# A change to a kernel

A Trainium2 kernel in raw Bass. Each change is traced through the code before it is run; then its result is given, and at the end why.

## The inputs

From the reference program:

~~~python
kernel_name = 'mk_seq_postln_d2_jaxref_r8_0f54eb'
~~~

The reference program's inputs, by name, type and shape:

~~~text
L0_attn_x: float32 [1, 2048, 128]
L0_attn_W_dkv: float32 [128, 32]
L0_attn_W_uk: float32 [32, 512]
L0_attn_W_uv: float32 [32, 512]
L0_attn_W_dq: float32 [128, 64]
L0_attn_W_uq: float32 [64, 512]
L0_attn_W_qr: float32 [64, 256]
L0_attn_W_kr: float32 [128, 32]
L0_attn_W_out: float32 [512, 128]
L0_attn_idx_wq: float32 [128, 256]
L0_attn_idx_wk: float32 [128, 64]
L0_attn_idx_w: float32 [4]
L0_attn_raw_delta: float32 [16]
L0_ffn_w_router: float32 [128, 32]
L0_ffn_w_gate: float32 [32, 128, 128]
L0_ffn_w_up: float32 [32, 128, 128]
L0_ffn_w_down: float32 [32, 128, 128]
L1_attn_gate_W: float32 [1152, 128]
L1_attn_value_W: float32 [128, 128]
L1_attn_gamma: float32 [128]
L1_attn_beta: float32 [128]
L1_ffn_Wg: float32 [8, 128]
L1_ffn_W1: float32 [8, 128, 88]
L1_ffn_W3: float32 [8, 128, 88]
L1_ffn_W2: float32 [8, 88, 128]
L1_ffn_Ws1: float32 [128, 176]
L1_ffn_Ws3: float32 [128, 176]
L1_ffn_Ws2: float32 [176, 128]
~~~

## The kernel

This version passes the check below. Parts that the changes do not touch are left out, as marked.

~~~python
from contextlib import ExitStack
import numpy as np
import concourse.bass as bass
from concourse import mybir
F32 = mybir.dt.float32
BF16 = mybir.dt.bfloat16
F16 = mybir.dt.float16
U32 = mybir.dt.uint32
ALU = mybir.AluOpType
ACT = mybir.ActivationFunctionType
P = 128
L = 2048
D = 128
NT = L // P
CKV, CQ = 32, 64
NH, DH, DR = 8, 64, 32
HALF = DR // 2
NIH = 4
KTS, LW = 96, 64
# ... lines 20 to 22 left out
QB = 16
NB = P // QB
GPB = 4
NG = NB * GPB
WIN = QB + LW
NS = P + WIN
PAD = LW
BIG = 1.0e30
LOW = -3.0e38
E0, C0 = 32, 80
# ... lines 33 to 35 left out
NXB = 4
NEW = 5
ONE_HOT = (1, 2, 3, 4)
KTM = max(ONE_HOT, default=0) + 1
KW = 3 * DR
# ... lines 41 to 47 stand in the diff
FIXED = LW // QB
WARM_TILE, WARM_K, WARM_P, WARM_T = 10, 2, 1, 0
# ... lines 50 to 57 left out
WR = 32
CH = 512
# ... lines 60 to 67 left out
def ring_order(n):
    return sum(1 for m in range(n) if m // NB not in ONE_HOT)
def gathered(o):
    return 64 * (o // RING + (1 if o % RING >= FIXED else 0))
def hot_order(n):
    return sum(1 for m in range(n) if m // NB in ONE_HOT)
# ... lines 74 to 76 left out
def hot_tiles(n):
    return sum(key_tiles(m) for m in range(n) if m // NB in ONE_HOT)
def chunk_base(t):
    return sum(chunks_of(u) for u in range(t))
N0, N1 = -2 * NB, NT * NB + 2 * NB + 3
STAGES = {"add": (1, 0, 1), "norm_scale": (2, 0, 1), "normalize": (3, 0, 1), "x1_t": (5, 1, 2), "x1_copy": (6, 1, 2),
          "router": (7, 1, 2), "route": (8, 1, 2), "gate_exp": (9, 1, 2), "cumulate": (9, 1, 2), "count": (10, 1, 2),
          "place": (10, 0, 2)}
WARM_TAIL = {1: 3, 2: 3, 3: 3, 4: 3, 5: 3, 6: 3, 8: 2, 9: 2, 10: 1, 12: 1, 14: 2, 15: 1}
def stage_step(stage, t):
    step, last_but_one, last = STAGES[stage]
    return NB * (t + 2) + step - (last if t == NT - 1 else last_but_one if t == NT - 2 else 0)
TILE_AT = {stage: {stage_step(stage, t): t for t in range(NT)} for stage in STAGES}
# ... lines 90 to 96 left out
        at = [TOP_STEPS if t == 1 else (c + 1) * TOP_STEPS // (nxt + 1) for c in range(nxt)]
# ... lines 98 to 146 left out
C_ID = 0
# ... lines 148 to 155 left out
C_ONES = C_RS + HALF
# ... lines 157 to 162 left out
    row = np.arange(P)
# ... lines 164 to 193 left out
def program(nc, dram, out):
    with ExitStack() as ctx:
        def sb(name, shape, dt=F32):
            return ctx.enter_context(nc.sbuf_tensor(name, shape, dt))
        def sem(name):
            return ctx.enter_context(nc.semaphore(name))
# ... lines 200 to 207 left out
        ident = cst[:, C_ID:C_ID + P]
        ones = cst[:, C_ONES:C_ONES + P]
# ... lines 210 to 226 left out
        w_q = sb("w_q", [CQ, 2 * NH * DR])
        w_vo = sb("w_vo", [2 * CKV, NH // 2, D])
        w_i = sb("w_i", [P, NIH])
        w_router = sb("w_router", [P, E0])
        kiT = sb("kiT", [P, L])
        qiT = sb("qiT", [P, 2, L])
        cq_region = sb("cq_region", [P, L])
        cqT = cq_region[0:CQ, :]
        klocT = sb("klocT", [P, PAD + L])
# ... lines 236 to 240 left out
        at = 2 * NG * P - NT * (DR + CKV) - NT * P
# ... lines 242 to 255 left out
        Q = sb("Q", [P, 2, P, NH])
        KT = sb("KT", [P, 2, GPB, P])
        S = sb("S", [P, 2, NS])
# ... lines 259 to 261 left out
        ot_region = sb("ot_region", [P, 2 * NB * QB * NH])
# ... lines 263 to 270 left out
        x1 = sb("x1", [P, 4, D])
        x1T = sb("x1T", [P, P])
# ... lines 273 to 278 left out
        ohsum = sb("ohsum", [P, E0])
        rjunk = sb("rjunk", [P, E0])
        gm = sb("gm", [P, NT])
        slot_in = sb("slot_in", [P, NT], U32)
# ... lines 283 to 289 stand in the diff
        key_part = [v.bitcast(BF16).rearrange("p (t n) -> p t n", t=KTM) for v in
                    (kmu_flat[:, 0:parts], kmu_flat[:, parts:2 * parts], zrow[:, 0:parts])]
        rank_t = zrow[:, parts:parts + NSEL]
        key_rest = zrow[:, parts + NSEL:parts + NSEL + KTM * (DR + CKV)].rearrange("p (t n) -> p t n", t=KTM)
# ... lines 294 to 309 left out
        at = (NHB + 2) * D + E1
        spread_f = cq_region[0:WR, at:at + (NHB - 1) * P // 2]
        ident_f = cq_region[:, at + (NHB - 1) * P // 2:at + (NHB - 1) * P // 2 + P // 2]
        psK = ctx.enter_context(nc.psum_tensor("psK", [P, CH], F32))
        psX = ctx.enter_context(nc.psum_tensor("psX", [P, CH], F32))
        psS = [ctx.enter_context(nc.psum_tensor(f"psS{i}", [P, CH], F32)) for i in range(2)]
        psP = ctx.enter_context(nc.psum_tensor("psP", [P, CH], F32))
        psI = [ctx.enter_context(nc.psum_tensor(f"psI{i}", [P, CH], F32)) for i in range(2)]
        psM = ctx.enter_context(nc.psum_tensor("psM", [P, CH], F32))
        PX = psX[:, 0:P]
# ... lines 320 to 335 stand in the diff
                             dram[w][EG * k:EG * (k + 1)].rearrange("e h f -> h e f")).then_inc(s_we[k % NEW], 16)
        def rotary_angles(eng, link, tmp, tables):
# ... lines 338 to 354 left out
        ring_block = [n for n in range(NT * NB) if n // NB not in ONE_HOT]
        hot_block = [n for n in range(NT * NB) if n // NB in ONE_HOT]
# ... lines 357 to 386 left out
        with nc.Block() as block:
            @block.sync
            def _(sp):
# ... lines 390 to 430 left out
                        sp.wait_ge(s["oh"], hot_tiles(n - 1 if b >= 1 else NB * ONE_HOT[m // NB - 1] + NB - 1))
# ... lines 432 to 436 left out
                for t in range(NT):
                    if t in ONE_HOT:
# ... lines 439 to 445 stand in the diff
                        src = bass.AP(val_rows_h, 4 * QB * CKV, [[CKV, WIN], [QB * CKV, NB - 4], [1, CKV]])
                        sp.dma_start(V[:, 0, 4:, :], src).then_inc(s["v_ld"], 16)
# ... lines 448 to 454 left out
                    if t + 1 in ONE_HOT:
                        o = ONE_HOT.index(t + 1)
                        sp.wait_ge(s["idx_ready"], t + 2)
# ... lines 458 to 478 stand in the diff
            @block.gpsimd
            def _(pool):
# ... lines 481 to 495 left out
                for t in range(NT):
                    if t not in ONE_HOT:
                        pool.wait_ge(s["idx_ready"], t + 1)
                        for g in range(FIXED * GPB if t == 0 else 0, NG):
# ... lines 500 to 506 left out
                                pool.wait_ge(s["kv_mm"], 2)
# ... lines 508 to 514 stand in the diff
                                ring[o % RING][:, g % GPB, DR:], None, key_rows,
                                bass.IndirectOffsetOnAxis(ap=idx[:, t, g:g + 1], axis=0),
                            ).then_inc(s_g[o % RING], 16)
# ... lines 518 to 525 left out
            def _(pe):
                warm_w = cst[:, C_TRI:C_TRI + P // 2].bitcast(BF16)
                warm_x = cst[:, C_TRI:C_TRI + P].bitcast(BF16)[:, None, :].to_broadcast([P, 2, 2 * P])
                def keep_warm(ps, count):
                    for _ in range(count):
                        pe.matmul(ps[:, :].rearrange("p (a n) -> p a n", a=2), warm_w, warm_x, start=True, stop=True,
                                  skip_group_check=True)
                def index_pair(t, u):
                    c, pair = u // 2, u % 2
                    w = min(CH, keys_of(t) - CH * c)
                    m = 2 * chunk_base(t) + u
                    if m == 0:
                        pe.wait_ge(s["kproj_cp"], 4)
                    else:
# ... lines 540 to 547 stand in the diff
                    for i, (lhs, rows) in enumerate(((w_idxk[:, :], P), (w_idxq[:, 0:P], P), (w_idxq[:, P:2 * P], P),
# ... lines 549 to 556 left out
                for h in range(2):
                    for i in range(8):
                        t = 8 * h + i
                        mm = pe.matmul([psS[0], psM][h][:, 64 * i:64 * i + 64], xT[:, P * t:P * (t + 1)], w_kv[:, :],
                                       start=True, stop=True, skip_group_check=True)
# ... lines 562 to 568 stand in the diff
                pe.wait_ge(s["ld_late"], 16 * 7)
                for h in range(NH):
                    mm = pe.matmul(psP[0:CQ, CKV * h:CKV * (h + 1)], w_uqT[:, h, :], w_ukT[:, h, :],
                                   start=True, stop=True, skip_group_check=True)
                mm.then_inc(s["w_mm"], 1)
                for j in range(2):
                    pe.wait_ge(s["w_cp"], 1 + j)
                    for h in range(4):
                        at = CKV * (h % 2)
                        mm = pe.matmul(psP[at:at + CKV, D * (h // 2):D * (h // 2 + 1)], w_uvT[:, 4 * j + h, :],
                                       w_out[:, 4 * j + h, :], start=True, stop=True, skip_group_check=True)
                    mm.then_inc(s["w_mm"], 1)
                def q_project(t):
                    if t == 0:
                        pe.wait_ge(s["w_cp"], 3)
                        pe.wait_ge(s["kproj_cp"], 4 * CHUNKS)
                        pe.wait_ge(s["lat_row"], 4)
# ... lines 586 to 593 stand in the diff
                        pe.wait_ge(s["qf_a"], 3 * (t + 1))
                    else:
# ... lines 596 to 607 stand in the diff
                        pe.wait_ge(s["lT_cp"], NT // 4)
                    keep_warm(psK, WARM_TILE if b == 2 else WARM_K)
# ... lines 610 to 616 stand in the diff
                    pe.wait_ge(s["kb"], 7)
                    for kt in range(kts):
                        o = hot_tiles(n) + kt
                        pe.wait_ge(s["oh"], o + 1)
                        for part in range(3):
# ... lines 622 to 633 stand in the diff
                                 ident[0:NSEL, 0:NSEL]).then_inc(s["w_mm"], 1)
                def scores(n):
                    t, b = divmod(n, NB)
                    if n >= 2:
                        pe.wait_ge(s["s_min"], n - 1)
                    if n >= 2 and (n - 2) // NB in ONE_HOT:
                        pe.wait_ge(s["vs_cp"], hot_order(n - 2) + 1)
                    if b == 1 and t >= 2:
# ... lines 642 to 648 stand in the diff
                        values_transpose(n)
                    ps = psS[n % 2]
                    qb = Q[:, t % 2, QB * b:QB * (b + 1), :].rearrange("p q h -> p (q h)")
                    for j in range(GPB):
# ... lines 653 to 660 stand in the diff
                    if n >= 2:
                        pe.wait_ge(s["o_cp"], n - 1)
                    if n // NB not in ONE_HOT:
                        keep_warm(psP, WARM_P if n + LAG_T < NT * NB else WARM_T)
# ... lines 665 to 671 stand in the diff
                    pe.wait_ge(s["v_ld"], 16 * (5 + t))
                    if n >= 1:
                        pe.wait_ge(s["o_cp"], n)
                    o = psP[0:CKV, 2 * P:3 * P]
                    pe.matmul(o, V[:, t % 2, b, :], PT[0:WIN, n % 2, P:2 * P], start=True, stop=False,
                              skip_group_check=True)
                    if t in ONE_HOT:
                        pe.wait_ge(s["vs_cp"], hot_order(n) + 1)
                    for j in range(GPB):
                        rows = vs[hot_order(n) % NVS][:, j, :] if t in ONE_HOT \
                            else ring[ring_order(n) % RING][:, j, 2 * DR:]
# ... lines 683 to 689 stand in the diff
                        pe.wait_ge(s["bn"], 3 * t)
# ... lines 691 to 725 stand in the diff
                                pe.wait_ge(s["lrot"], 2)
# ... lines 727 to 729 left out
                                pe.wait_ge(s["lT_cp"], i - 1)
# ... lines 731 to 766 stand in the diff
                        if c == 0 and t >= 2:
                            act.wait_ge(s["topk"], TOP_STEPS * (t - 1))
                        act.wait_ge(s["i_relu"], 2 * m + 1)
                        act.activation(SC[:, t % 2, CH * c:CH * c + w], R[:, (m // 2) % 2, 0, 0:w], ACT.Copy,
                                       scale=w_i[:, 0:1]).then_inc(s["i_first"], 1)
# ... lines 772 to 811 left out
                def q_softplus(t):
                    act.wait_ge(s["q_chain"], 5 * t + 1)
# ... lines 814 to 820 stand in the diff
                    act.wait_ge(s["q_e"], 2 * t + 1)
                    act.activation(qe[:, :, :, :], qe[:, :, :, :], ACT.Ln, bias=1.0).then_inc(s["q_e"], 1)
                def q_copies(t):
                    act.wait_ge(s["q_chain"], 5 * (t + 1))
                    act.activation(QF[:, :, DR:DR + HALF], QF[:, :, HALF:DR], ACT.Copy).then_inc(s["qf_a"], 1)
# ... lines 826 to 834 stand in the diff
                    act.wait_ge(s["s_min"], n + 1)
# ... lines 836 to 842 stand in the diff
                    act.wait_ge(s["orec"], n + 1)
                    pr = PR[:, n % 4, 0:NS]
                    act.activation(pr, pr, ACT.Copy, scale=rinv[:, n % 2:n % 2 + 1]).then_inc(s["p_nrm"], 1)
# ... lines 846 to 862 stand in the diff
                                   ).then_inc(s["vs_cp"], 1)
                def rank_copy():
                    act.wait_ge(s["w_mm"], 4)
                    act.wait_ge(s["zslots"], 64)
# ... lines 867 to 881 stand in the diff
                    copied.then_inc(s["o_cp"], 1)
                def norm_scale(t):
                    act.wait_ge(s["bn"], 3 * t + 3)
                    act.activation(lnv[:, 0, 0:1], mv[:, 0, 1:2], ACT.Ln,
                                   bias=cst[:, C_EPS:C_EPS + 1]).then_inc(s["ln_a"], 1)
                    act.wait_ge(s["ln_a"], 2 * t + 1)
                    act.activation(lnv[:, 1, 0:1], lnv[:, 0, 0:1], ACT.Exp, scale=-0.5).then_inc(s["ln_a"], 1)
# ... lines 889 to 895 stand in the diff
                    act.activation(rex[:, :], rlog[:, :], ACT.Exp, bias=rsm[:, 0:1],
                                   accum_out=rsm[:, 1:2]).then_inc(s["lg_e"], 1)
                for n in range(N0, N1):
                    st, b = divmod(n, NB)
# ... lines 900 to 905 left out
                    if 0 <= n - LAG_T < NT * NB:
                        p_copy(n - LAG_T)
                    if 0 <= n - LAG_W < NT * NB:
                        o_copy(n - LAG_W)
# ... lines 910 to 916 stand in the diff
                        for i in range(NT // 4):
                            act.wait_ge(s["lT"], 4 * i + 4)
                            act.activation(klocT[2 * DR:, PAD + CH * i:PAD + CH * (i + 1)], [psK, psP][i % 2][2 * DR:, :],
# ... lines 920 to 937 left out
            def _(dve):
# ... lines 939 to 954 left out
                    dve.tensor_tensor(dst, dst, cst[:, m:m + P], ALU.add).then_inc(s["im"], 1)
# ... lines 956 to 966 left out
                            dve.tensor_copy(idx_half[ONE_HOT.index(t)], idxf[:, :]).then_inc(s["topk"], 1)
# ... lines 968 to 970 left out
                        dve.sem_inc(s["idx_ready"], 1)
# ... lines 972 to 1025 left out
                for i, (a, b, op) in enumerate(((m1, m2, ALU.subtract), (m2, m1, ALU.add))):
                    link(dve.tensor_tensor(rtmp[:, 0, :, :], a, ck, ALU.mult))
                    link(dve.tensor_tensor(rtmp[:, 1, :, :], b, sk, ALU.mult))
                    dve.tensor_tensor(lrow[:, :, 3 * DR + HALF * i:3 * DR + HALF * (i + 1)], rtmp[:, 0, :, :],
# ... lines 1030 to 1036 stand in the diff
                                      30.0, None, ALU.min).then_inc(s["q_chain"], 1)
                def q_products(t):
                    dve.wait_ge(s["q_e"], 2 * t + 2)
# ... lines 1040 to 1045 left out
                    dve.tensor_tensor(qt[:, :, :, :], mu.to_broadcast([P, 4, NH * 2, HALF]),
                                      rot[:, 0:4, t, None, :].to_broadcast([P, 4, NH * 2, HALF]),
                                      ALU.mult).then_inc(s["q_chain"], 1)
# ... lines 1049 to 1055 stand in the diff
                    dve.tensor_tensor(to[:, :, :, 0:HALF], tc[:, :, :, 0, :], ts[:, :, :, 1, :],
                                      ALU.subtract).then_inc(s["q_chain"], 1)
# ... lines 1058 to 1071 left out
                    dve.tensor_tensor(slot[:, :, 0:2 * DR].rearrange("p j (a f) -> p j a f", a=2), mu,
                                      rank.to_broadcast([P, GPB, 2, DR]), ALU.mult).then_inc(s["g_rot"], 1)
# ... lines 1074 to 1090 stand in the diff
                                      ALU.mult).then_inc(s["k_ev"], 1)
                def split_keys():
# ... lines 1093 to 1097 left out
                    dve.tensor_copy(hi, src).then_inc(s["kb"], 1)
                    dve.wait_ge(s["kb"], 2)
                    dve.tensor_tensor(key_rest, src, hi, ALU.subtract).then_inc(s["kb"], 1)
                    dve.wait_ge(s["kb"], 3)
                    dve.tensor_copy(mid, key_rest).then_inc(s["kb"], 1)
                    dve.wait_ge(s["kb"], 4)
                    dve.tensor_tensor(key_rest, key_rest, mid, ALU.subtract).then_inc(s["kb"], 1)
                    dve.wait_ge(s["kb"], 5)
                    dve.tensor_copy(lo, key_rest).then_inc(s["kb"], 1)
                    dve.wait_ge(s["kb"], 6)
                    for v in key_part:
                        ins = dve.tensor_copy(v[:, :, 0:DR], v[:, :, DR:2 * DR])
# ... lines 1110 to 1116 stand in the diff
                    dve.tensor_tensor_reduce(out=S[:, n % 2, :], in0=psS[n % 2][:, 0:NS], in1=cst[:, m:m + NS],
                                             scale=1.0, scalar=3.0e38, op0=ALU.add, op1=ALU.min,
                                             accum_out=nmin[:, n % 2:n % 2 + 1]).then_inc(s["s_min"], 1)
                def row_inverse(n):
                    dve.wait_ge(s["p_exp"], n + 1)
                    if n >= 2:
# ... lines 1123 to 1129 stand in the diff
                    dve.bn_stats(out=stats[:, 0, :], in_=xa[:, :]).then_inc(s["bn"], 1)
                    dve.wait_ge(s["bn"], 3 * t + 2)
                    dve.bn_aggr(out=mv[:, 0, :], in_=stats[:, 0, :]).then_inc(s["bn"], 1)
                def normalize(t):
                    dve.wait_ge(s["ln_a"], 2 * t + 2)
                    if t >= 4:
                        dve.wait_ge(s["x1d"], t - 3)
                        dve.wait_ge(s["x1_cp"], t - 3)
# ... lines 1138 to 1144 stand in the diff
                    dve.wait_ge(s["lg_cp"], t + 1)
                    dve.max(out=r8[:, :], in_=rlog[:, :]).then_inc(s["rt_a"], 1)
                    dve.wait_ge(s["rt_a"], 4 * t + 1)
                    dve.tensor_scalar(rsm[:, 0:1], r8[:, 0:1], -1.0, None, ALU.mult).then_inc(s["rt"], 1)
                    dve.max_index(out=r8i[:, :], in_max=r8[:, :], in_values=rlog[:, :]).then_inc(s["rt"], 1)
                    dve.wait_ge(s["rt"], 5 * t + 2)
                    dve.tensor_copy(rsm[:, 2:3], r8i[:, 0:1]).then_inc(s["rt"], 1)
                    dve.wait_ge(s["rt"], 5 * t + 3)
# ... lines 1153 to 1159 stand in the diff
                                             accum_out=rsm[:, 3:4]).then_inc(s["rte"], 1)
                def place(t):
                    dve.wait_ge(s["rte"], t + 1)
                    dve.wait_ge(s["lg_e"], t + 1)
                    dve.tensor_scalar(rsm[:, 4:5], rsm[:, 3:4], float(C0), None, ALU.is_le).then_inc(s["rt_a"], 1)
# ... lines 1165 to 1168 left out
                    dve.tensor_tensor(gm[:, t:t + 1], rsm[:, 5:6], rsm[:, 4:5], ALU.mult).then_inc(s["plc"], 1)
# ... lines 1170 to 1176 left out
                for n in range(N0, N1):
                    st, b = divmod(n, NB)
# ... lines 1179 to 1215 left out
def second_part(nc, dram, out, ctx, sem, m, k):
    cst, ident, xr, gm, w_ex, s_we = k["cst"], k["ident"], k["xr"], k["gm"], k["w_ex"], k["s_we"]
# ... lines 1218 to 1220 left out
    bank = k["banks"]
# ... lines 1222 to 1241 left out
    def sb(name, shape, dt=F32):
        return ctx.enter_context(nc.sbuf_tensor(name, shape, dt))
# ... lines 1244 to 1253 left out
    oh = sb("oh", [P, 2, TPC, E1])
# ... lines 1255 to 1354 left out
    def second_tensor(pe):
        warm_w = cst[:, C_TRI:C_TRI + P // 2].bitcast(BF16)
        warm_x = cst[:, C_TRI:C_TRI + P].bitcast(BF16)[:, None, :].to_broadcast([P, 2, 2 * P])
        def keep_warm(ps, count):
            for _ in range(count):
                pe.matmul(ps[:, :].rearrange("p (a n) -> p a n", a=2), warm_w, warm_x, start=True, stop=True,
                          skip_group_check=True)
# ... lines 1362 to 1722 left out
            dve.tensor_reduce(lmax[:, :], l4, mybir.AxisListType.X, ALU.max).then_inc(s["rt"], 1)
# ... lines 1724 to 1729 left out
            dve.tensor_reduce(lsum[:, :], lg[:, :, :], mybir.AxisListType.X, ALU.add).then_inc(s["rt"], 1)
# ... lines 1731 to 1744 left out
            dve.tensor_copy(t8f[:, :, :], t8i[:, :, :]).then_inc(s["rt"], 1)
        def route_weights(c):
            b = 14 * c
            dve.tensor_tensor(den[:, 0, :], t8[:, :, 0], t8[:, :, 1], ALU.add).then_inc(s["rt"], 1)
            dve.wait_ge(s["rt"], b + 9)
            dve.tensor_scalar(den[:, 0, :], den[:, 0, :], SUM_EPS, None, ALU.add).then_inc(s["rt"], 1)
# ... lines 1751 to 1927 left out
~~~

## The check

Each version is built for the chip and then run in the instruction-level simulator with its race detector on. The run must end, and the outputs must be finite and agree with the reference within bounds. A version can fail by a data race, a semaphore race, a deadlock, NaN or inf, wrong values, a read of memory that it has not written, or a refusal by the build. The simulator fills memory that was never written with NaN and refuses most reads of bytes that still belong to an earlier tile. The race detector takes semaphore waits and drains, with what follows from them, as order. Queue order serves between TensorE's matmuls and transposes, except in the row-tile case below; on another engine it does not order a compute instruction's write after an earlier compute instruction's read, whatever the distance. It also counts as data races, when nothing orders them, two engines on one PSUM bank and 32-partition quadrant, reads included; two matmuls from different row tiles of one tiling mode into one bank and quadrant; and two Pool instructions in which different Q7 cores both read or both write the same 16 partitions, the cores being counted from each operand's start partition. A wait on an engine's compute instruction covers its earlier compute instructions. Most reads of SBUF or PSUM bytes last written under another tensor's name are refused, padding included.

## Change 1, to the kernel above

~~~diff
--- before.py
+++ after.py
@@ -41,7 +41,7 @@
 GW = GPB * KW
 RING_G, RING_X, RING_W = 21, 3, 4
 RING = RING_G + RING_X + RING_W
-NVS, NOH = 7, 6
+NVS, NOH = 7, 10
 LAG_S, LAG_M, LAG_E, LAG_R, LAG_N, LAG_T, LAG_W = 1, 2, 3, 4, 5, 6, 7
 LAG_SCATTER = 6
 SPACE = 64
@@ -283,7 +283,8 @@
         slot_out = sb("slot_out", [P, NT], U32)
         zrow = sb("zrow", [P, 5 * P])
         one_hot = [tab[:, :, :, :].rearrange("p a t f -> p (a t f)")[:, CH // 2 * i:CH // 2 * (i + 1)].bitcast(BF16)
-                   for i in range(NOH)]
+                   for i in range(6)]
+        one_hot += [ot_region[:, NH * P + CH // 2 * i:NH * P + CH // 2 * (i + 1)].bitcast(BF16) for i in range(NOH - 6)]
         idx_all = [rtmp[:, i, :, :].rearrange("p t f -> p (t f)").bitcast(F16) for i in range(2)]
         parts = KTM * KW // 2
         kmu_flat = kmu[:, :, :].rearrange("p t f -> p (t f)")
@@ -320,16 +321,31 @@
         PY = psS[1][:, 3 * P:4 * P]
         names = """ld_cst ld_tab ld_x ld_x2 ld_w ld_raw ld_late zeroed zslots kv_mm
             w_mm w_cp kproj kproj_cp rope_p lat_row key_l mu lrot kr_out val_out g_rot lT lT_cp rope rope_a
-            i_mm i_relu i_first comb im topk idx_ready q_mm q_e q_chain qf_a q_t q_cp
-            k_t k_ev s_mm s_min p_exp p_t p_cp pv orec p_nrm o_cp v_ld
-            y_mm bn ln_a x1_n x1d x1_t x1_cp lg_mm lg_e rt_a rt cum_mm lg_cp rte plc slots_ready ld_l1
-            kb oh oh_mm vs_t vs_cp ix_w""".split()
+            i_mm i_relu i_first comb im topk idx_ready q_e q_chain qf_a q_cp
+            pe_a pe_b k_ev s_min p_exp p_cp orec p_nrm o_cp v_ld
+            bn ln_a x1_n x1d x1_cp lg_e rt_a rt lg_cp rte plc slots_ready ld_l1
+            kb oh vs_cp ix_w""".split()
         s = {n: sem("s_" + n) for n in names}
         s_we = [sem(f"s_we{i}") for i in range(NEW)]
         s_sct = [sem(f"s_sct{i}") for i in range(4)]
         s_g = [sem(f"s_g{i}") for i in range(RING)]
         s_ib = [sem(f"s_ib{i}") for i in range(2)]
         index_pairs, index_steps = index_plan()
+        def q_project_step(t):
+            return NB * (t - 1) if t >= 1 else -NB - 1
+        def q_transpose_step(t, j):
+            return NB * (t - 1) + 4 + 2 * j
+        Q_AT = {q_project_step(t): t for t in range(NT)}
+        QT_AT = {q_transpose_step(t, j): (t, j) for t in range(NT) for j in range(2)}
+        LAST_Y = NB * (NT + 1) - 1
+        def tail_of(n):
+            return (n in index_pairs or n in Q_AT or n in QT_AT or n == LAST_Y
+                    or any(n in TILE_AT[stage] for stage in ("x1_t", "router", "cumulate")))
+        a_steps = [n for n in range(N0, N1 + 1) if tail_of(n - 1) or LAG_T <= n < NT * NB + LAG_W]
+        def first_half(n):
+            return sum(1 for m in a_steps if m <= n)
+        def second_half(n):
+            return min(max(n + 1, 0), NT * NB + LAG_S)
         def load_experts(sp, k):
             for i, w in enumerate(("w_gate", "w_up", "w_down")):
                 sp.dma_start(w_ex[k % NEW][:, i, :, :],
@@ -439,7 +455,7 @@
                         for b in range(2):
                             load_indices(t, b)
                     if t >= 2:
-                        sp.wait_ge(s["pv"], NB * (t - 1))
+                        sp.wait_ge(s["pe_a"], first_half(NB * (t - 1) - 1 + LAG_W))
                     if t == 0:
                         for b in range(4):
                             sp.dma_start(V[:, 0, b, :], val_rows[PAD:PAD + WIN, :]).then_inc(s["v_ld"], 16)
@@ -458,21 +474,21 @@
                         to = idx_rows[o].rearrange("(g a) r -> a g r", a=GPB)
                         for a in range(GPB):
                             sp.dma_start(to[a], idx_half[o][32 * a:32 * a + 32, :]).then_inc(s["ix_w"], 16)
-                sp.wait_ge(s["oh_mm"], hot_tiles(NT * NB))
+                sp.wait_ge(s["pe_b"], second_half(hot_block[-1]))
                 sp.wait_ge(s["i_relu"], 4 * chunk_base(NT))
                 sp.wait_ge(s["comb"], 3 * chunk_base(NT))
                 sp.dma_start(w_value, dram["value_W"]).then_inc(s["ld_l1"], 16)
                 sp.dma_start(w_gates, dram["gate_W"]).then_inc(s["ld_l1"], 16)
                 for k in range(NEW):
                     load_experts(sp, k)
-                sp.wait_ge(s["q_mm"], NT)
+                sp.wait_ge(s["pe_a"], first_half(q_project_step(NT - 1) + 1))
                 sp.dma_start(w_down, dram["W_hid2"]).then_inc(s["ld_l1"], 16)
                 sp.dma_start(gamma, dram["gamma"]).then_inc(s["ld_l1"], 16)
                 sp.dma_start(beta, dram["beta"]).then_inc(s["ld_l1"], 16)
                 sp.dma_start(w_g8, dram["Wg"]).then_inc(s["ld_l1"], 16)
                 sp.dma_start(spread_f, dram["spread"]).then_inc(s["ld_l1"], 16)
                 sp.dma_start(ident_f, dram["ident16"]).then_inc(s["ld_l1"], 16)
-                sp.wait_ge(s["pv"], NB * NT)
+                sp.wait_ge(s["pe_a"], first_half(NB * NT - 1 + LAG_W))
                 sp.dma_start(w_up[:, 0, :], dram["W_hid1"]).then_inc(s["ld_l1"], 16)
                 sp.dma_start(w_up[:, 1, :], dram["W_hid3"]).then_inc(s["ld_l1"], 16)
                 second_sync(sp)
@@ -508,7 +524,7 @@
                             if g % GPB == 0 and o == RING - RING_W:
                                 pool.wait_ge(s["w_cp"], 3)
                             if g % GPB == 0 and o >= RING:
-                                pool.wait_ge(s["pv"], ring_block[o - RING] + 1)
+                                pool.wait_ge(s["pe_a"], first_half(ring_block[o - RING] + LAG_W))
                             if g % GPB:
                                 link(pool.memset(spacer[:, :], 0.0))
                             pool.indirect_dma_start(
@@ -540,8 +556,9 @@
                         pe.wait_ge(s["i_relu"], 2 * m)
                     for i in range(2):
                         lhs = qiT[64 * i:64 * i + 64, pair, P * t:P * (t + 1)]
-                        pe.matmul(psI[i][:, 0:w], lhs, kiT[64 * i:64 * i + 64, CH * c:CH * c + w],
-                                  start=True, stop=True).then_inc(s["i_mm"], 1)
+                        mm = pe.matmul(psI[i][:, 0:w], lhs, kiT[64 * i:64 * i + 64, CH * c:CH * c + w],
+                                       start=True, stop=True)
+                    return mm
                 pe.wait_ge(s["ld_w"], 16 * 7)
                 pe.wait_ge(s["ld_x"], 16)
                 def project(c):
@@ -562,7 +579,7 @@
                     mm.then_inc(s["kv_mm"], 1)
                 for t in range(2):
                     for u in range(2):
-                        index_pair(t, u)
+                        index_pair(t, u).then_inc(s["i_mm"], 1)
                 for c in range(1, CHUNKS):
                     project(c)
                 pe.wait_ge(s["kproj_cp"], 4 * CHUNKS)
@@ -586,8 +603,7 @@
                         pe.wait_ge(s["mu"], 4)
                     if t >= 1:
                         pe.wait_ge(s["q_cp"], 2 * t)
-                    pe.matmul(psM[:, :], cqT[:, P * t:P * (t + 1)], w_q[:, :], start=True,
-                              stop=True).then_inc(s["q_mm"], 1)
+                    return pe.matmul(psM[:, :], cqT[:, P * t:P * (t + 1)], w_q[:, :], start=True, stop=True)
                 def q_transpose(t, j):
                     if j == 0:
                         pe.wait_ge(s["q_chain"], 5 * (t + 1))
@@ -596,12 +612,11 @@
                         pe.wait_ge(s["q_cp"], 2 * t + 1)
                     for h in range(4):
                         mm = pe.transpose(psM[:, P * h:P * (h + 1)], QF[:, 4 * j + h, :], ident)
-                    mm.then_inc(s["q_t"], 1)
+                    return mm
                 def front(n):
                     t, b = divmod(n, NB)
                     if t in ONE_HOT:
-                        front_one_hot(n)
-                        return
+                        return front_one_hot(n)
                     if n >= 1:
                         pe.wait_ge(s["k_ev"], n)
                     else:
@@ -610,7 +625,7 @@
                     pe.wait_ge(s["g_rot"], ring_order(n) + 1)
                     for j in range(GPB):
                         mm = pe.transpose(psK[0:KW, P * j:P * (j + 1)], ring[ring_order(n) % RING][:, j, :], ident)
-                    mm.then_inc(s["k_t"], 1)
+                    return mm
                 def front_one_hot(n):
                     kts = key_tiles(n)
                     pe.wait_ge(s["k_ev"], n)
@@ -622,12 +637,11 @@
                             mm = pe.matmul(psK[0:KW, :], key_part[part][:, kt, :], one_hot[o % NOH],
                                            start=(kt == 0 and part == 0), stop=(kt == kts - 1 and part == 2),
                                            skip_group_check=True)
-                        mm.then_inc(s["oh_mm"], 1)
+                    return mm
                 def values_transpose(n):
                     for j in range(GPB):
-                        mm = pe.transpose(psS[n % 2][:, 2 * P + CKV * j:2 * P + CKV * (j + 1)], KT[2 * DR:3 * DR, n % 2, j, :],
-                                          ident[2 * DR:3 * DR, 2 * DR:3 * DR])
-                    mm.then_inc(s["vs_t"], 1)
+                        pe.transpose(psS[n % 2][:, 2 * P + CKV * j:2 * P + CKV * (j + 1)], KT[2 * DR:3 * DR, n % 2, j, :],
+                                     ident[2 * DR:3 * DR, 2 * DR:3 * DR])
                 def rank_transpose():
                     pe.wait_ge(s["rope"], 12)
                     pe.transpose(PX[0:2 * DR, 0:NSEL], rank_tab[0:NSEL, :, :, :].rearrange("p a k f -> p (a k f)"),
@@ -642,7 +656,6 @@
                         pe.wait_ge(s["bn"], 3 * (t - 2) + 1)
                     if b == NB - 1 and t >= 1:
                         out_project(t - 1)
-                        pe.wait_ge(s["y_mm"], t)
                     pe.wait_ge(s["k_ev"], n + 1)
                     pe.wait_ge(s["q_cp"], 2 * t + 2)
                     if t in ONE_HOT:
@@ -653,8 +666,8 @@
                         pe.matmul(ps[32 * j:32 * j + 32, 0:P], qb[0:KW, 32 * j:32 * j + 32], KT[0:KW, n % 2, j, :],
                                   start=True, stop=True, skip_group_check=True)
                     w0 = PAD if t == 0 and b < 4 else P * t + QB * b
-                    pe.matmul(ps[:, P:NS], qb[2 * DR:, :], klocT[2 * DR:, w0:w0 + WIN],
-                              start=True, stop=True, skip_group_check=True).then_inc(s["s_mm"], 1)
+                    return pe.matmul(ps[:, P:NS], qb[2 * DR:, :], klocT[2 * DR:, w0:w0 + WIN],
+                                     start=True, stop=True, skip_group_check=True)
                 def p_transpose(n):
                     if n >= 1:
                         pe.wait_ge(s["p_cp"], n)
@@ -665,7 +678,7 @@
                     pe.wait_ge(s["p_nrm"], n + 1)
                     for i in range(2):
                         mm = pe.transpose(psP[:, P * i:P * (i + 1)], PR[:, n % 4, P * i:P * (i + 1)], ident)
-                    mm.then_inc(s["p_t"], 1)
+                    return mm
                 def weighted(n):
                     t, b = divmod(n, NB)
                     pe.wait_ge(s["p_cp"], n + 1)
@@ -683,7 +696,7 @@
                         mm = pe.matmul(o[:, 32 * j:32 * j + 32], rows,
                                        PT[:, n % 2, 32 * j:32 * j + 32], start=False, stop=(j == GPB - 1),
                                        skip_group_check=True)
-                    mm.then_inc(s["pv"], 1)
+                    return mm
                 def out_project(t):
                     pe.wait_ge(s["o_cp"], NB * (t + 1))
                     if t == NT - 1:
@@ -691,35 +704,58 @@
                     for h in range(NH // 2):
                         mm = pe.matmul(PY, OT[:, t % 2, h, :, :].rearrange("p b q -> p (b q)"), w_vo[:, h, :],
                                        start=(h == 0), stop=(h == NH // 2 - 1), skip_group_check=True)
-                    mm.then_inc(s["y_mm"], 1)
+                    return mm
                 def x1_transpose(t):
                     if t >= 1:
                         pe.wait_ge(s["rte"], t)
                     pe.wait_ge(s["x1_n"], t + 1)
-                    pe.transpose(PX, x1[:, t % 4, :], ident).then_inc(s["x1_t"], 1)
+                    return pe.transpose(PX, x1[:, t % 4, :], ident)
                 def router(t):
                     pe.wait_ge(s["x1_cp"], t + 1)
-                    pe.matmul(PX[:, 0:E0], x1T[:, :], w_router[:, :], start=True, stop=True,
-                              skip_group_check=True).then_inc(s["lg_mm"], 1)
+                    return pe.matmul(PX[:, 0:E0], x1T[:, :], w_router[:, :], start=True, stop=True,
+                                     skip_group_check=True)
                 def cumulate(t):
                     pe.wait_ge(s["rt"], 5 * t + 4)
                     pe.matmul(PX[:, E0:2 * E0], cst[:, C_TRI:C_TRI + P], onehot[:, :], start=True, stop=False,
                               skip_group_check=True)
-                    pe.matmul(PX[:, E0:2 * E0], ones, ohsum[:, :], start=False, stop=True,
-                              skip_group_check=True).then_inc(s["cum_mm"], 1)
-                for n in range(N0, N1):
-                    st, b = divmod(n, NB)
-                    keep_warm(psK, WARM_TAIL.get(n - NT * NB, 0))
+                    return pe.matmul(PX[:, E0:2 * E0], ones, ohsum[:, :], start=False, stop=True,
+                                     skip_group_check=True)
+                def tail(n):
+                    mm = None
+                    for t, u in index_pairs.get(n, ()):
+                        mm = index_pair(t, u)
+                    if n in QT_AT:
+                        mm = q_transpose(*QT_AT[n])
+                    if n in Q_AT:
+                        mm = q_project(Q_AT[n])
+                    if n == LAST_Y:
+                        mm = out_project(NT - 1)
+                    if n in TILE_AT["x1_t"]:
+                        mm = x1_transpose(TILE_AT["x1_t"][n])
+                    if n in TILE_AT["router"]:
+                        mm = router(TILE_AT["router"][n])
+                    if n in TILE_AT["cumulate"]:
+                        mm = cumulate(TILE_AT["cumulate"][n])
+                    return mm
+                for n in range(N0, N1 + 1):
+                    mm = tail(n - 1)
+                    if n < N1:
+                        keep_warm(psK, WARM_TAIL.get(n - NT * NB, 0))
                     if 0 <= n - LAG_T < NT * NB:
-                        p_transpose(n - LAG_T)
+                        mm = p_transpose(n - LAG_T)
                     if 0 <= n - LAG_W < NT * NB:
-                        weighted(n - LAG_W)
+                        mm = weighted(n - LAG_W)
+                    if n in a_steps:
+                        mm.then_inc(s["pe_a"], 1)
                     if n == 1:
                         rank_transpose()
+                    mm = None
                     if 0 <= n < NT * NB:
-                        front(n)
+                        mm = front(n)
                     if 0 <= n - LAG_S < NT * NB:
-                        scores(n - LAG_S)
+                        mm = scores(n - LAG_S)
+                    if mm is not None:
+                        mm.then_inc(s["pe_b"], 1)
                     if n == -NB:
                         for i in range(NT // 4):
                             if i == 0:
@@ -731,36 +767,20 @@
                             for j in range(4):
                                 pe.transpose([psK, psP][i % 2][:, P * j:P * (j + 1)], lrow[:, 4 * i + j, :],
                                              ident).then_inc(s["lT"], 1)
-                    for t, u in index_pairs.get(n, ()):
-                        index_pair(t, u)
-                    if 0 <= st + 1 < NT:
-                        if b == 4:
-                            q_transpose(st + 1, 0)
-                        if b == 6:
-                            q_transpose(st + 1, 1)
-                        if b == 0 and st + 1 >= 1:
-                            q_project(st + 1)
-                    if n == -NB - 1:
-                        q_project(0)
-                    if n == NB * (NT + 1) - 1:
-                        out_project(NT - 1)
-                    if n in TILE_AT["x1_t"]:
-                        x1_transpose(TILE_AT["x1_t"][n])
-                    if n in TILE_AT["router"]:
-                        router(TILE_AT["router"][n])
-                    if n in TILE_AT["cumulate"]:
-                        cumulate(TILE_AT["cumulate"][n])
                 second_tensor(pe)
             @block.scalar
             def _(act):
-                def relu_pair(t, u):
+                def relu_pair(t, u, n=None):
                     c, pair = u // 2, u % 2
                     w = min(CH, keys_of(t) - CH * c)
                     m = 2 * chunk_base(t) + u
                     if m // 2 >= 2:
                         act.wait_ge(s["comb"], 3 * (m // 2 - 1))
+                    if n is None:
+                        act.wait_ge(s["i_mm"], m + 1)
+                    else:
+                        act.wait_ge(s["pe_a"], first_half(n + 1))
                     for i in range(2):
-                        act.wait_ge(s["i_mm"], 2 * m + i + 1)
                         act.activation(R[:, (m // 2) % 2, 2 * pair + i, 0:w], psI[i][:, 0:w],
                                        ACT.Relu).then_inc(s["i_relu"], 1)
                     if pair == 0:
@@ -814,7 +834,7 @@
                     if t == 0:
                         act.wait_ge(s["rope_p"], 12)
                     if t >= 1:
-                        act.wait_ge(s["q_t"], 2 * t)
+                        act.wait_ge(s["pe_a"], first_half(q_transpose_step(t - 1, 1) + 1))
                     act.activation(QF[:, :, 2 * DR:3 * DR], psM[:, 0:NH * CKV].rearrange("p (h d) -> p h d", h=NH),
                                    ACT.Copy, scale=-SCALE).then_inc(s["qf_a"], 1)
                     act.activation(qe[:, :, :, :], qe[:, :, :, :], ACT.Exp).then_inc(s["q_e"], 1)
@@ -826,9 +846,9 @@
                     act.activation(QF[:, :, DR + HALF:2 * DR], QF[:, :, 0:HALF], ACT.Copy,
                                    scale=-1.0).then_inc(s["qf_a"], 1)
                 def q_evac(t, j):
-                    act.wait_ge(s["q_t"], 2 * t + j + 1)
+                    act.wait_ge(s["pe_a"], first_half(q_transpose_step(t, j) + 1))
                     if t >= 2 and j == 0:
-                        act.wait_ge(s["s_mm"], NB * (t - 1))
+                        act.wait_ge(s["pe_b"], second_half(NB * (t - 1) - 1 + LAG_S))
                     act.activation(Q[:, t % 2, :, 4 * j:4 * j + 4].rearrange("p q h -> p h q"),
                                    psM[:, :].rearrange("p (h q) -> p h q", h=4), ACT.Copy).then_inc(s["q_cp"], 1)
                 def exps(n):
@@ -836,7 +856,7 @@
                     if n == 0:
                         act.wait_ge(s["zeroed"], 5)
                     if n >= 4:
-                        act.wait_ge(s["p_t"], n - 3)
+                        act.wait_ge(s["pe_a"], first_half(n - 4 + LAG_T))
                     act.activation(PR[:, n % 4, 0:NS], S[:, n % 2, :], ACT.Exp, bias=nmin[:, n % 2:n % 2 + 1],
                                    scale=-1.0, accum_out=psumr[:, n % 4:n % 4 + 1]).then_inc(s["p_exp"], 1)
                 def p_norm(n):
@@ -846,17 +866,14 @@
                 def k_copy(n):
                     if n // NB in ONE_HOT:
                         return
-                    act.wait_ge(s["k_t"], ring_order(n) + 1)
-                    if n >= 2:
-                        act.wait_ge(s["s_mm"], n - 1)
+                    act.wait_ge(s["pe_b"], second_half(n))
                     act.activation(KT[0:KW, n % 2, :, :].rearrange("p g i -> p (g i)"), psK[0:KW, :],
                                    ACT.Copy).then_inc(s["k_ev"], 1)
                 def values_copy(n):
                     m = hot_order(n)
-                    act.wait_ge(s["vs_t"], m + 1)
                     act.wait_ge(s["s_min"], n + 1)
                     if m >= NVS:
-                        act.wait_ge(s["pv"], hot_block[m - NVS] + 1)
+                        act.wait_ge(s["pe_a"], first_half(hot_block[m - NVS] + LAG_W))
                     else:
                         act.wait_ge(s["kproj"], 4 * CHUNKS)
                     act.activation(vs[m % NVS].rearrange("p j n -> p (j n)"), psS[n % 2][:, 2 * P:3 * P], ACT.Copy
@@ -867,15 +884,13 @@
                     act.wait_ge(s["val_out"], 32)
                     act.activation(rank_t[0:2 * DR, :], PX[0:2 * DR, 0:NSEL], ACT.Copy).then_inc(s["w_cp"], 1)
                 def p_copy(n):
-                    act.wait_ge(s["p_t"], n + 1)
-                    if n >= 1:
-                        act.wait_ge(s["pv"], n)
+                    act.wait_ge(s["pe_a"], first_half(n + LAG_T))
                     act.activation(PT[:, n % 2, :], psP[:, 0:2 * P], ACT.Copy).then_inc(s["p_cp"], 1)
                 def o_copy(n):
                     t, b = divmod(n, NB)
-                    act.wait_ge(s["pv"], n + 1)
+                    act.wait_ge(s["pe_a"], first_half(n + LAG_W))
                     if b == 0 and t >= 2:
-                        act.wait_ge(s["y_mm"], t - 1)
+                        act.wait_ge(s["pe_b"], second_half(NB * t))
                     src = psP[0:CKV, 2 * P:3 * P].rearrange("p (q h k) -> p k h q", q=QB, h=NH // 2)
                     for k in range(2):
                         copied = act.activation(OT[CKV * k:CKV * (k + 1), t % 2, :, b, :], src[:, k, :, :], ACT.Copy)
@@ -889,7 +904,7 @@
                 def x1_copy(t):
                     act.wait_ge(s["x1_n"], t + 1)
                     act.activation(xr[:, t, :], x1[:, t % 4, :], ACT.Copy, scale=2.0).then_inc(s["x1d"], 1)
-                    act.wait_ge(s["x1_t"], t + 1)
+                    act.wait_ge(s["pe_a"], first_half(stage_step("x1_t", t) + 1))
                     act.activation(x1T[:, :], PX, ACT.Copy).then_inc(s["x1_cp"], 1)
                 def gate_exp(t):
                     act.wait_ge(s["rt"], 5 * t + 1)
@@ -910,7 +925,7 @@
                     if n == 2:
                         rank_copy()
                     for t, u in index_pairs.get(n - 1, ()):
-                        relu_pair(t, u)
+                        relu_pair(t, u, n - 1)
                     if 0 <= n < NT * NB:
                         k_copy(n)
                     if n == -NB:
@@ -1030,7 +1045,7 @@
                                       rtmp[:, 1, :, :], op).then_inc(s["lrot"], 1)
                     dve.wait_ge(s["lrot"], i + 1)
                 def q_min(t):
-                    dve.wait_ge(s["q_mm"], t + 1)
+                    dve.wait_ge(s["pe_a"], first_half(q_project_step(t) + 1))
                     if t >= 1:
                         dve.wait_ge(s["q_chain"], 5 * t)
                     dve.tensor_scalar(qe[:, :, :, :], psM[:, NH * CKV:].rearrange("p (h k f) -> p h k f", h=NH, k=2),
@@ -1049,7 +1064,7 @@
                 def q_rotate(t):
                     dve.wait_ge(s["q_chain"], 5 * t + 3)
                     if t >= 1:
-                        dve.wait_ge(s["q_t"], 2 * t)
+                        dve.wait_ge(s["pe_a"], first_half(q_transpose_step(t - 1, 1) + 1))
                     parts = qt[:, :, :, :].rearrange("p (a c) (h k) f -> p a c h k f", a=2, k=2)
                     tc, ts = parts[:, :, 0, :, :, :], parts[:, :, 1, :, :, :]
                     to = QF[:, :, :].rearrange("p h (a g) -> p a h g", g=DR)[:, 0:4:3, :, :]
@@ -1074,17 +1089,15 @@
                 def key_match(n):
                     m = hot_order(n)
                     dve.wait_ge(s_ib[m % 2], 16 * (m // 2 + 1))
+                    if m >= 2:
+                        dve.wait_ge(s["pe_b"], second_half(hot_block[m - 2]))
                     for kt in range(key_tiles(n)):
                         o = hot_tiles(n) + kt
-                        if o >= NOH:
-                            dve.wait_ge(s["oh_mm"], o - NOH + 1)
                         dve.tensor_scalar(one_hot[o % NOH], idx_all[m % 2], cst[:, C_KEY + kt:C_KEY + kt + 1], None,
                                           ALU.is_equal).then_inc(s["oh"], 1)
                 def key_rank(n):
-                    dve.wait_ge(s["oh_mm"], hot_tiles(n + 1))
+                    dve.wait_ge(s["pe_b"], second_half(n))
                     dve.wait_ge(s["w_cp"], 4)
-                    if n >= 2:
-                        dve.wait_ge(s["s_mm"], n - 1)
                     to = KT[0:KW, n % 2, :, :].rearrange("p g i -> p (g i)").rearrange("p (q r) -> p q r", r=NSEL)
                     src = psK[0:KW, :].rearrange("p (q r) -> p q r", r=NSEL)
                     dve.tensor_tensor(to, src, rank_t[0:KW, None, :].to_broadcast([KW, QB, NSEL]),
@@ -1110,7 +1123,7 @@
                     ins.then_inc(s["kb"], 1)
                 def s_minimum(n):
                     t, b = divmod(n, NB)
-                    dve.wait_ge(s["s_mm"], n + 1)
+                    dve.wait_ge(s["pe_b"], second_half(n + LAG_S))
                     if n >= 2:
                         dve.wait_ge(s["p_exp"], n - 1)
                     m = C_MASK0 if t == 0 and b < 4 else C_MASK
@@ -1123,7 +1136,10 @@
                         dve.wait_ge(s["p_nrm"], n - 1)
                     dve.reciprocal(rinv[:, n % 2:n % 2 + 1], psumr[:, n % 4:n % 4 + 1]).then_inc(s["orec"], 1)
                 def add_inputs(t):
-                    dve.wait_ge(s["y_mm"], t + 1)
+                    if t < NT - 1:
+                        dve.wait_ge(s["pe_b"], second_half(NB * (t + 2)))
+                    else:
+                        dve.wait_ge(s["pe_a"], first_half(LAST_Y + 1))
                     dve.tensor_tensor(xa[:, :], PY, xr[:, t, :], ALU.add).then_inc(s["bn"], 1)
                 def row_stats(t):
                     dve.wait_ge(s["bn"], 3 * t + 1)
@@ -1138,7 +1154,7 @@
                     dve.tensor_scalar(x1[:, t % 4, :], xa[:, :], mv[:, 0, 0:1], lnv[:, 1, 0:1], ALU.subtract,
                                       ALU.mult).then_inc(s["x1_n"], 1)
                 def route(t):
-                    dve.wait_ge(s["lg_mm"], t + 1)
+                    dve.wait_ge(s["pe_a"], first_half(stage_step("router", t) + 1))
                     if t >= 1:
                         dve.wait_ge(s["lg_e"], t)
                     dve.tensor_copy(rlog[:, :], PX[:, 0:E0]).then_inc(s["lg_cp"], 1)
@@ -1153,7 +1169,7 @@
                     dve.tensor_scalar(onehot[:, :], cst[:, C_IOTA:C_IOTA + E0], rsm[:, 2:3], None,
                                       ALU.is_equal).then_inc(s["rt"], 1)
                 def count(t):
-                    dve.wait_ge(s["cum_mm"], t + 1)
+                    dve.wait_ge(s["pe_a"], first_half(stage_step("cumulate", t) + 1))
                     dve.tensor_tensor(ohsum[:, :], ohsum[:, :], onehot[:, :], ALU.add).then_inc(s["rt"], 1)
                     dve.tensor_tensor_reduce(out=rjunk[:, :], in0=PX[:, E0:2 * E0], in1=onehot[:, :], scale=1.0,
                                              scalar=0.0, op0=ALU.mult, op1=ALU.add,
~~~

### Trace

1. Hunks in order.
- NOH goes 6→10. Four extra `one_hot` slots are placed at `ot_region` columns 1024..2047.
- The semaphore list loses i_mm-style stage counters such as q_mm, q_t, k_t, s_mm, p_t, pv, y_mm, oh_mm and vs_t. It gains `pe_a`, `pe_b` and the helpers `tail_of`, `a_steps`, `first_half`, `second_half`.
- SP and Pool waits on pv, oh_mm and q_mm are recast.
- PE functions return their last matmul. The tail of step n runs at the head of step n+1, with one `pe_a` and one `pe_b` increment per step. `pe.wait_ge(s["y_mm"], t)` in `scores` goes.
- ACT waits (relu, q_softplus, q_evac, exps, k_copy, values_copy, p_copy, o_copy, x1_copy) and DVE waits (q_min, q_rotate, key_match, key_rank, s_minimum, add_inputs, route, count) are recast.

2. Count of `pe_b`. `front(n)` runs for 0..127 and `scores(n-1)` for steps 1..128. So `mm is not None` holds on steps 0..128, which is 129 increments. `second_half(n)` gives n+1, capped at NT*NB+LAG_S = 129. Step 0 gives 1, step 64 gives 65, step 128 gives 129. The counts agree.

3. Count of `pe_a`. `a_steps` holds steps 6..134 and every step whose predecessor has a tail. On 6..133 `p_transpose` sets mm, and on 134 `weighted(127)` does. On other steps `tail(n-1)` returns a matmul in each listed branch. The loop now ends at N1 = 147 inclusive. LAST_Y = 135 increments at step 136, and cumulate(15) at 143 increments at 144. No member leaves mm as None. At step 1 `rank_transpose` comes after the increment and keeps w_mm. Each increment sits on one PE queue, so a count names one step; the order of issue is also the order of completion, since the Trainium skill states that matmuls complete in program order. No semaphore race appears.

4. Order of PE work. The old tail of n ran after the lT block at n == -NB and before `keep_warm` of n+1. `tail(n-1)` precedes `keep_warm` now, so the order is unchanged.

5. Does a coarser `pe_a` close a cycle? At step s the first half needs p_nrm(s-6), p_copy(s-7), o_copy(s-8) and values_copy(s-7). Of these, p_copy and o_copy belong to ACT iteration s-1, and p_nrm by LAG_N = 5 also. `p_copy(n)` waited for p_t n+1 and pv n before. `first_half(n+6)` means exactly p_transpose(n) and weighted(n-1). `exps(n)` takes step n+2, and ACT's own work for that ends by iteration n+1, before iteration n+3. These close.

6. Could one step hold two index pairs? `index_pair` waits `i_relu` ≥ 2*m, and the relu of the first pair now waits for the step's whole first half. Two pairs in one tail would hang. The plan's lines are left out. The earlier code bears on it: `relu_pair` for step n sits in ACT iteration n+1 after `p_copy(n-5)`. That waited for the transpose in PE step n+1, behind the tail of n. Two pairs at any step from 5 to 126 would have hung there too, so the passing plan has at most one there. For earlier steps the placement is not printed. The four preamble pairs carry `i_mm` 1..4, and relu waits m+1, which matches m = 0..3.

7. Does a coarser `pe_b` close a cycle? `k_copy(n)` and `key_rank(n)` now wait for scores(n-1). That needs k_ev n (block n-1), s_min n-2 (s_minimum(n-3)), and vs_cp for n-3. At n-1 = 8t+1 it needs bn from add_inputs(t-2), scheduled at step 8t+1, one step before key_rank(8t+2). At n-1 = 8t+7 it needs o_copy(8t-1), ACT iteration 8t+6. All belong to earlier iterations, apart from values_copy(n-3), whose place is left out. By its s_min dependence it can run by iteration n. No cycle shows in the printed lines.

8. `key_match` with ten slots. KTM = 5. Block m writes tiles whose slot predecessors are o-10. Blocks m-1 and m together have at most 5+5 tiles if `key_tiles` is bounded by KTM, as the indexing `key_part[part][:, kt, :]` requires. So o-10 lies in block m-2 or earlier. The new wait is `second_half(hot_block[m-2])`, covering front of that block. For m = 2 that is step 8, count 9. The overwrite is ordered.

9. New one-hot bytes. OT spans 2*4*8*16 = 1024 floats, if it starts at column 0, so `NH * P` = 1024 begins just beyond it. The last slot ends at 1024+4*256 = 2048, the width of `ot_region`. Each slot is 256 floats, 512 bf16, matching the others. DVE writes each slot before `oh` lets PE read it. The other aliases of this region are in left-out lines; no conflict is shown.

10. Values and keys. `values_copy` loses vs_t, but s_min n+1 follows `s_minimum(n)`, which waits `second_half(n+1)`, hence scores(n) with its transpose. `q_evac(t,0)` waits scores(8(t-1)-1) at step 8(t-1), which matches. `o_copy` at b = 0 waits step 8t, where scores(8(t-1)+7) runs out_project(t-2). `add_inputs(t)` waits step 8(t+2), where out_project(t) ran; for t = 14 that is 129, for t = 15 the tail of 135. These hold.

11. The removed y_mm wait. In scores(8t+7), `out_project(t-1)` writes PY, which is psS[1] columns 384..511, from OT and w_vo with K = 64 at rows 0..63. The last scores matmul uses `qb[2 * DR:, :]`, K = 64 at rows 64..127, also into psS[1] because 8t+7 is odd. These are different row tiles of one 64-row mode, in one bank and the same quadrants. Does anything order them now? The waits on k_ev n+1 and q_cp 2t+2 do not depend on out_project. Between them stand four matmuls with `qb[0:KW]`, K = 96, which needs the full 128-row mode and shares rows 0..63 with out_project and 64..95 with the last one. They are not row tiles of the same mode as either neighbour, so queue order serves for each step: out_project, then K = 96, then the last. The order follows through them. The Trainium skill also states that matmuls start and finish in program order. The chain is thinner than the removed wait, and a purely pairwise test would reject it.

12. PSUM users of psS[1] on other engines. DVE's add_inputs reads PY after `pe_b` at step 8(t+2), which includes the last scores matmul there. The next psS[1] scores has b = 1 and waits bn. No overlap appears.

13. DMA and Pool. `ring` reuse waits weighted of `ring_block[o - RING]` at step +7. V reload waits weighted(8(t-1)-1). W_hid1 waits step 134. SP waits q_project(15) at step 113. Each equals its old meaning or is later.

14. Weighing. Counts, slots and signals agree. The riskiest access is the last scores matmul of block 8t+7 after out_project, closed by the four K = 96 matmuls `qb[0:KW, ...]` between them. If that chain is not accepted, a data race would come first. Hidden aliasing of `ot_region` remains possible. The forecast is a pass, with real doubt on step 11.

Verdict before the run: it passes the check (chance of passing: 62 in 100).

### Result

The version failed with a data race.

~~~text
PsumBankConflict: PSUM bank conflict (core 0): PE WRITE(psS1) and the earlier PE WRITE(psS1) both use PSUM bank 3, partitions 0-31, and nothing orders them: the earlier instruction is PE instruction #421 and engine PE is only synchronized with PE instructions through #402. PSUM collision: two Tensor Engine matmuls from different row tiles (stationary operands at SBUF partitions 0 and 64, tiling mode 64x128) write the same PSUM bank quadrant (partitions 0-127 and 0-127) without ordering. The PE array runs different row tiles of one tiling mode concurrently; on trn2 this is NRT error 1004 (PSUM_COLLISION) at 4 or more fp32 columns per matmul and silently wrong sums at 1-2 columns.
Prior Instruction I-2963 :  PE Matmult out=[dt.float32@psS1_set+384:[[512, 128], [1, 128]]] in=[dt.float32@w_vo_set+384:[[512, 64], [1, 128]], dt.float32@ot_region_set+384:[[2048, 64], [1, 128]]] start_tensor_calc=False stop_tensor_calc=True tile_size=(64, 128) tile_position=(0, 0) 
Current Instruction I-2974 :  PE Matmult out=[dt.float32@psS1_set+128:[[512, 128], [1, 80]]] in=[dt.float32@klocT_set+135408:[[2112, 64], [1, 80]], dt.float32@Q_set+132992:[[2048, 64], [1, 128]]] start_tensor_calc=True stop_tensor_calc=True tile_size=(64, 128) tile_position=(64, 0)  update:S[s_pe_b]++1
~~~

## Trying a fix

Step 11 names the pair: `out_project` (psS1+384, row position 0) and the last scores matmul (psS1+128, position 64). Its K = 96 chain gives no order; PE is synchronized only through #402, before #421. The deleted `y_mm` wait must return, with an increment on `out_project`.

~~~diff
--- before.py
+++ after.py
@@ -325,5 +325,5 @@
             pe_a pe_b k_ev s_min p_exp p_cp orec p_nrm o_cp v_ld
             bn ln_a x1_n x1d x1_cp lg_e rt_a rt lg_cp rte plc slots_ready ld_l1
-            kb oh vs_cp ix_w""".split()
+            kb oh vs_cp ix_w y_mm""".split()
         s = {n: sem("s_" + n) for n in names}
         s_we = [sem(f"s_we{i}") for i in range(NEW)]
@@ -656,5 +656,6 @@
                         pe.wait_ge(s["bn"], 3 * (t - 2) + 1)
                     if b == NB - 1 and t >= 1:
-                        out_project(t - 1)
+                        out_project(t - 1).then_inc(s["y_mm"], 1)
+                        pe.wait_ge(s["y_mm"], t)
                     pe.wait_ge(s["k_ev"], n + 1)
                     pe.wait_ge(s["q_cp"], 2 * t + 2)
~~~

The 15 calls in `scores` use t = 1 to 15 and raise `y_mm` to exactly t before each wait, so the last scores matmul follows the finished projection. The call for tile 15 keeps its `pe_a` increment and has no later scores. The wait needs only the matmul just issued, so it closes no cycle. One semaphore returns where many were freed. Hidden aliases of `ot_region` or a later scheduling cycle remain the risk. Chance of passing: 86 in 100.

The patched version passed the check.

The pass confirms that the restored increment and self-wait order the two matmuls and that no second fault shows; it was not run on a chip. The patch cures the fault and gives up the removal of one counter. "must return" is too strong: any wait before the last scores matmul that covers `out_project` would serve. This one also holds back the K = 96 matmuls, as before the change.

## Why change 1 failed

The check decides it: queue order serves between TensorE's matmuls and transposes, except for two matmuls from different row tiles of one tiling mode into one bank and quadrant, and only waits and drains, with what follows from them, count as order for such a pair. Before the change, the increment on the last matmul of `out_project` and `pe.wait_ge(s["y_mm"], t)` supplied that.

The Trainium skill's PSUM page measures error 1004 for two writes from different row tiles of one mode into one bank and quadrant. Whether the K = 96 matmuls between keep them apart on a chip is unclear.

The trace in hindsight. Step 11 reached the exact pair, then closed it wrongly with "queue order serves for each step: out_project, then K = 96, then the last". It assumed that a matmul of another tiling mode passes an order on.

The support drawn from in-order start and finish does not help: the Trainium skill's PSUM page leaves synchronising row tiles to software. Step 11 itself had noted that the remaining waits "do not depend on out_project", which was enough for a finding. It also omitted `values_transpose(n)`, which stands between the two in the failing block, since t = 1 is in `ONE_HOT`; that adds no wait on `out_project` either. Step 14 then forecast a pass above its own named race.

The `pe_b` total of 129 in step 2 holds, and the patched version leaves it unchanged. Step 10 gives 129 as the step for `t = 14`: the step is 128, and 129 is its `pe_b` count.

To carry over. When a PE self-wait is removed, check whether the matmuls on either side come from different row tiles of one tiling mode into one PSUM bank and quadrant. If so, look for a remaining wait or drain that covers the earlier one, and do not count matmuls issued between them as order.
